# A change to a kernel

A Trainium2 kernel in raw Bass. Each change is traced through the code before it is run; then its result is given, and at the end why.

## The inputs

From the reference program:

~~~python
kernel_name = 'mk_xattn_ffn_d2_seqx_r8_8733a9'
~~~

The reference program's inputs, by name, type and shape:

~~~text
x: float32 [8, 128, 128]
ctx_1024: float32 [8, 128, 128]
L0_xattn_wqg: float32 [128]
L0_xattn_bqg: float32 [128]
L0_xattn_wkg: float32 [128]
L0_xattn_bkg: float32 [128]
L0_xattn_wvg: float32 [128]
L0_xattn_bvg: float32 [128]
L0_xattn_wql: float32 [128]
L0_xattn_bql: float32 [128]
L0_xattn_wkl: float32 [128]
L0_xattn_bkl: float32 [128]
L0_xattn_wvl: float32 [128]
L0_xattn_bvl: float32 [128]
L0_xattn_wp: float32 [128]
L0_xattn_bp: float32 [128]
L0_ffn_sim_matrix: float32 [128, 16]
L0_ffn_gates: float32 [16]
L0_ffn_q_proj: float32 [16, 128, 64]
L0_ffn_k_proj: float32 [16, 128, 64]
L0_ffn_v_proj: float32 [16, 128, 64]
L0_ffn_o_proj: float32 [16, 64, 128]
L1_xattn_Wk: float32 [128, 128]
L1_xattn_bk: float32 [128]
L1_xattn_Wq: float32 [128, 128]
L1_xattn_bq: float32 [128]
L1_xattn_Wc: float32 [128, 128]
L1_xattn_bc: float32 [128]
L1_ffn_Wg: float32 [128, 8]
L1_ffn_W1: float32 [8, 128, 176]
L1_ffn_W2: float32 [8, 128, 176]
L1_ffn_W3: float32 [8, 176, 128]
L1_ffn_Ws1: float32 [128, 352]
L1_ffn_Ws2: float32 [128, 352]
L1_ffn_Ws3: float32 [352, 128]
~~~

## The kernel

This version passes the check below. Parts that the changes do not touch are left out, as marked.

~~~python
import math
from contextlib import ExitStack
import concourse.bass as bass
from concourse import mybir
F32 = mybir.dt.float32
F32R = mybir.dt.float32r
BF16 = mybir.dt.bfloat16
I32 = mybir.dt.int32
U32 = mybir.dt.uint32
ALU = mybir.AluOpType
ACT = mybir.ActivationFunctionType
AX = mybir.AxisListType
NB = 8
T = 128
C = 128
H0, D0 = 4, 32
E0, HD = 16, 64
H1, D1 = 16, 8
E1, HID = 8, 176
HS = 2 * HID
HALF = NB // 2
EPS = 1e-5
NEG = -1e30
RUP = HS + E1 * HID
NSHARED = HS // 128
NROUTED = E1 * HID // 128
NCH = NSHARED + NROUTED + 1
S0_SCALE = C ** -0.5
A_SCALE = HD ** -0.5
S1_SCALE = D1 ** -0.5
Q3 = 4 * NB + 3
NU = 2 * NB
F4 = Q3 + 20
W4 = 14
LAST = F4 + 2 * NCH + 4
ON_POOL = 2 * NCH - 2
WQG, BQG, WQL, BQL, WVG, BVG, WVL, BVL, WP = range(9)
R_BP, R_BC, R_BK, R_BQ = range(4)
def bc(ap, axis, n):
    a = ap.unsqueeze(axis)
    shape = list(a.shape)
    shape[axis] = n
    return a.to_broadcast(shape)
def build(nc, x_d, ctx_d, ctxT_d, cols_d, rows_d, kv_d, wattn_d, wqkv_d, wo_d, wa_d, wb_d, wdn_d, wg_d, out_d):
    starts, ends = {}, {}
    with ExitStack() as ctx:
        def sb(name, shape, dt=F32):
            t = ctx.enter_context(nc.sbuf_tensor(name, shape, dt))
            ends[name] = nc.sbuf_base
            starts[name] = nc.sbuf_base - math.prod(shape[1:]) * mybir.dt.size(dt)
            return t
        def over(name, shape, dt, under, skip=0):
            at = starts[under] + skip
            assert at + math.prod(shape[1:]) * mybir.dt.size(dt) <= ends[under]
            return nc.alloc_sbuf_tensor_at(name, shape, dt, offset=at)
        def sem(name):
            return ctx.enter_context(nc.semaphore(name))
# ... lines 58 to 73 left out
        ident = sb("ident", [128, 128])
# ... lines 75 to 108 left out
        best = sb("best", [T, HALF, 8])
        where = sb("where", [T, HALF, 8], U32)
        wheref = sb("wheref", [T, HALF, 2])
        gin = sb("gin", [T, NB, E0])
        gex = sb("gex", [T, NB, E0])
        rw = sb("rw", [T, NB, E0])
        parts = sb("parts", [T, 2, 128], BF16)
        partsT = sb("partsT", [128, 2, T], BF16)
        rwT = sb("rwT", [HALF * E0, 2, T])
        wparts = sb("wparts", [T, NB, 128], BF16)
        wT = sb("wT", [128, NB * T], BF16)
        hm = sb("hm", [C, 2, E0, T])
        qk = sb("qk", [T, 2, 2 * HD])
        v2 = sb("v2", [T, 2, 2, HD])
        qkT = sb("qkT", [HD, 2, 2, T])
        s2 = sb("s2", [T, 2, T])
        mx2 = sb("mx2", [T, NB])
        nmx2 = sb("nmx2", [T, NB])
        den2 = sb("den2", [T, NB])
        rden2 = sb("rden2", [T, NB])
# ... lines 129 to 146 left out
        yq = sb("yq", [T, H1, D1])
        yT = sb("yT", [C, 2, T])
        vT = exT[:, 0, :, :].rearrange("p a n -> p (a n)").rearrange("p (v n) -> p v n", v=2)
        bd = exT[:, 1, :, :].rearrange("p a n -> p (a n)").rearrange("p (f v i n) -> p f v i n", f=2, v=2, i=HALF)
        early = mixT[:, :, :].rearrange("p r t -> p (r t)")
        sc = early[:, 0:512].rearrange("p (f v i e) -> p f v i e", f=2, v=2, i=HALF)
        sc2 = early[:, 512:1024].rearrange("p (f v i e) -> p f v i e", f=2, v=2, i=HALF)
        ff = hm[:, :, :, :].rearrange("p a e t -> p (a e t)").rearrange("p (k n) -> p k n", n=4 * T)
        gated, hid = ff[:, 0:2, :], ff[:, 2:4, :]
        outT = xna[:, :, :].rearrange("p b c -> p (b c)").rearrange("p (h n) -> p h n", h=2)
        x4hi = over("x4hi", [C, NB * T], F32R, "wqkv")
        x4lo = over("x4lo", [C, NB * T], F32R, "wqkv", 4 * NB * T)
        walo = over("walo", [C, RUP], F32R, "wa")
        wblo = over("wblo", [C, RUP], F32R, "wb")
        wdlo = over("wdlo", [128, NCH, C], F32R, "wdn")
        wahi = over("wahi", [C, RUP], F32R, "ksp")
        wbhi = over("wbhi", [C, RUP], F32R, "ksp", 4 * RUP)
        wdhi = sb("wdhi", [128, NCH, C], F32R)
        hparts = qs[:, :, :, :].rearrange("p b g t -> p (b g t)").rearrange("p (k n) -> p k n", n=4 * T)
# ... lines 166 to 168 left out
        rw_d = nc.dram_tensor("rw_rows", (NB * E0, T), F32, kind="Internal").ap()
        psum = ctx.enter_context(nc.psum_tensor("psum", [128, 8, 512], F32))
        PB = [psum[:, i, :] for i in (0, 4, 1, 5, 2, 6, 7, 3)]
# ... lines 172 to 212 left out
        yT_ready = sem("yT_ready"); c_ready = sem("c_ready"); x3_stats = sem("x3_stats")
        xn4_ready = sem("xn4_ready"); xn4T_ps = sem("xn4T_ps"); xn4T_ready = sem("xn4T_ready")
        rt_ps = sem("rt_ps"); rt_used = sem("rt_used"); rin_ready = sem("rin_ready"); rex_ready = sem("rex_ready")
        wparts_ready = sem("wparts_ready"); wT_ps = sem("wT_ps"); wT_ready = sem("wT_ready")
        up_ready = sem("up_ready"); gated_ready = sem("gated_ready"); prod_ready = sem("prod_ready")
        hid_ready = sem("hid_ready"); hhi_ready = sem("hhi_ready"); hlo_ready = sem("hlo_ready")
        x4hi_ready = sem("x4hi_ready"); x4lo_ready = sem("x4lo_ready")
        whi_ready = sem("whi_ready"); wlo_ready = sem("wlo_ready"); down_done = sem("down_done")
        out_ready = sem("out_ready"); stored = sem("stored")
        def bs(hf):
            return slice(HALF * hf, HALF * hf + HALF)
        def head_rows(h):
            return slice(D0 * h, D0 * h + D0)
        def chunk_rows(ch):
            return min(128, RUP - 128 * ch)
        def is_routed(k):
            return NSHARED <= k % NCH < NSHARED + NROUTED
        def n_routed(k):
            return NROUTED * (k // NCH) + min(max(k % NCH + 1 - NSHARED, 0), NROUTED)
        def routed_chunk(r):
            return (r - 1) // NROUTED * NCH + NSHARED + (r - 1) % NROUTED
        def rwm_of(b):
            return 0 if b in (1, 3, 5) else 1
        def rwm_turn(b):
            return (1, 1, 2, 2, 3, 3, 4, 5)[b]
        def tail(hf):
            return Q3 + 2 * (HALF * hf + HALF - 1) + 10
        def quarter(j):
            return slice(32 * j, 32 * j + 32)
        def score_bank(j):
            return 2 * (j % 2)
        def turned_score_bank(j):
            return 4 + 3 * (j % 2)
        def key_bank(hf):
            return 0 if hf else 5
        def turned_key_bank(b):
            return (6, 7, 7, 3, 7, 3, 7, 3)[b]
        def keys_of(hf):
            return slice(HALF * H1 * hf, HALF * H1 * hf + HALF * H1)
        def query_bank(b):
            return 7 if b < HALF else 6
        def router_bank(hf):
            return 5 if hf else 6
        def weights_in(hf):
            return tail(hf) + 6 + 3 * hf
        def b_read(eng, k):
            if is_routed(k):
                eng.wait_ge(prod_ready, n_routed(k))
            else:
                eng.wait_ge(hid_ready, k + 1)
        block = ctx.enter_context(nc.Block())
        @block.sync
        def _(sp):
            sp.dma_start(xr[:, bs(0), :], x_d[:, bs(0), :]).then_inc(ld_x[0], 16)
            sp.dma_start(cx[:, bs(0), :], ctx_d[:, bs(0), :]).then_inc(ld_ctx[0], 16)
            sp.dma_start(xr[:, bs(1), :], x_d[:, bs(1), :]).then_inc(ld_x[1], 16)
            sp.dma_start(cx[:, bs(1), :], ctx_d[:, bs(1), :]).then_inc(ld_ctx[1], 16)
            sp.dma_start(rowv[:, :], rows_d.partition_broadcast(128)).then_inc(ld_vec, 16)
            sp.dma_start(cxT[:, :], ctxT_d).then_inc(ld_ctxT, 16)
            sp.dma_start(wattn[:, :, :], wattn_d).then_inc(ld_attn, 16)
            sp.dma_start(wqkv[:, :, :], wqkv_d).then_inc(ld_qkv, 16)
            sp.dma_start(wo[:, :, :], wo_d).then_inc(ld_o, 16)
            sp.dma_start(wa[:, :], wa_d).then_inc(ld_up, 16)
            sp.dma_start(wb[:, :], wb_d).then_inc(ld_up, 16)
            sp.dma_start(wg[:, :], wg_d).then_inc(ld_up, 16)
            full = RUP // 128
            sp.dma_start(wdn[:, 0:full, :], wdn_d[0:full * 128, :].rearrange("(k p) c -> p k c", p=128)).then_inc(ld_dn, 16)
            sp.dma_start(wdn[0:RUP - full * 128, full, :], wdn_d[full * 128:RUP, :]).then_inc(ld_dn, 16)
            def store_rw(hf):
                rows_of = slice(HALF * E0 * hf, HALF * E0 * hf + HALF * E0)
                sp.wait_ge(rwT_ready, hf + 1)
                sp.dma_start(rw_d[rows_of, :], rwT[:, hf, :]).then_inc(rw_stored, 16)
                sp.wait_ge(rw_stored, 16 * (hf + 1))
            def load_rwb(b):
                if b < HALF:
                    sp.wait_ge(att_ready, 2)
                else:
                    sp.wait_ge(hm_ready, 4 * (b - 1))
                sp.dma_start(rwb[b % 2].rearrange("p e t -> p (e t)"),
                             rw_d[E0 * b:E0 * b + E0, :].rearrange("e t -> (e t)").partition_broadcast(128)).then_inc(ld_rwb[b % 2], 16)
            def load_rwm(b):
                if b >= 2:
                    sp.wait_ge(mix_ready, b if b == NB - 1 else b - 1)
                for j in range(2):
                    sp.dma_start(rwm[rwm_of(b)][HD * j:HD * j + HD, :, :],
                                 rw_d[E0 * b:E0 * b + E0, :].rearrange("(r j) t -> j r t", j=2)[j, :, :].partition_broadcast(HD)).then_inc(ld_rwm[rwm_of(b)], 16)
            store_rw(0)
            load_rwb(2)
            load_rwb(3)
            load_rwm(0)
            load_rwm(1)
            store_rw(1)
            for b in range(HALF, NB):
                load_rwb(b)
                load_rwm(b - 2)
            load_rwm(NB - 2)
            load_rwm(NB - 1)
            for hf in range(2):
                sp.wait_ge(out_ready, hf + 1)
                sp.dma_start(out_d[:, 512 * hf:512 * hf + 512], outT[:, hf, :]).then_inc(stored, 16)
            sp.wait_ge(stored, 32)
        @block.gpsimd
        def _(pool):
            steps = [0]
            def link(ins):
                steps[0] += 1
                ins.then_inc(pool_step, 1)
                pool.wait_ge(pool_step, steps[0])
            link(nc.gpsimd.memset(ident[:, :], 0.0))
            nc.gpsimd.affine_select(out=ident[:, :], in_=ident[:, :], compare_op=ALU.not_equal, fill=1.0, base=0,
# ... lines 323 to 325 left out
            def power(dst, src, signal):
                nc.gpsimd.tensor_tensor(dst, src, m16[:, 0:src.shape[1]], ALU.pow).then_inc(signal, 1)
            def rstd_of(n, k, b0, b1):
                pool.wait_ge(ve_ready, n)
                power(rstd[:, k, b0:b1], ve[:, k, b0:b1], rstd_ready)
# ... lines 331 to 340 left out
            for hf in range(2):
                rstd_of(3 + hf, 1, HALF * hf, HALF * hf + HALF)
                pool.wait_ge(hn_ready, hf + 1)
                power(rhn[:, bs(hf)], hn[:, bs(hf)], rhn_ready)
            nc.gpsimd.memset(wparts[:, :, :], 0.0).then_inc(zeroed, 1)
            nc.gpsimd.memset(msp[:, :, :], 0.0).then_inc(zeroed, 1)
            link(nc.gpsimd.memset(vm[:, :, :, :], 0.0))
            link(nc.gpsimd.memset(vm[:, :, :, D1:D1 + 1], 1.0))
            def fill_vm(b):
                if b >= 2:
                    pool.wait_ge(pv_done, b - 1)
                nc.gpsimd.tensor_copy(vm[:, b % 2, :, 0:D1], cx[:, b, :].rearrange("p (h i) -> p h i", i=D1)).then_inc(vm_ready, 1)
            def add_bc(b):
                pool.wait_ge(xn3_ready, b + 1)
                nc.gpsimd.tensor_tensor(xr[:, b, :], xr[:, b, :], rows[:, R_BC, :], ALU.add).then_inc(xbc_ready, 1)
            pool.wait_ge(ld_ctx[0], 16)
            pool.wait_ge(ld_ctx[1], 16)
            def low_part(dst, src, hi):
                return nc.gpsimd.tensor_tensor(dst, src, hi.bitcast(F32), ALU.subtract)
            def split_weights(ch):
                n = chunk_rows(ch)
                c = slice(128 * ch, 128 * ch + n)
                pool.wait_ge(whi_ready, ch + 1)
                low_part(walo[:, c], wa[:, c], wahi[:, c])
                low_part(wblo[:, c], wb[:, c], wbhi[:, c])
                low_part(wdlo[0:n, ch, :], wdn[0:n, ch, :], wdhi[0:n, ch, :]).then_inc(wlo_ready, 1)
            for b in range(NB):
                rstd_of(5 + b, 2, b, b + 1)
# ... lines 369 to 374 left out
            def split_x4(hf):
                cols4 = slice(512 * hf, 512 * hf + 512)
                pool.wait_ge(x4hi_ready, hf + 1)
                low_part(x4lo[:, cols4], xn4T[:, cols4], x4hi[:, cols4]).then_inc(x4lo_ready, 1)
            def split_hidden(k):
                n = chunk_rows(k % NCH)
                pool.wait_ge(hhi_ready, k + 1)
                if k >= 3:
                    pool.wait_ge(down_done, k - 2)
                low_part(hlo[0:n, k % 3, :], hid[0:n, k % 2, :], hhi[0:n, k % 3, :]).then_inc(hlo_ready, 1)
            for s in range(Q3, LAST):
                for b in range(NB):
# ... lines 387 to 396 left out
        def _(act):
            act.dma_start(colsim[:, :], cols_d).then_inc(ld_vec, 16)
            for h in range(H0):
                act.dma_start(kv[head_rows(h), :, :].rearrange("p v e -> p (v e)"), kv_d[h, :].partition_broadcast(D0)).then_inc(ld_vec, 16)
            act.wait_ge(ld_vec, 16 * 6)
            nc.scalar.activation(sgate[:, :], gates[:, :], ACT.Exp, scale=-1.0).then_inc(egate_ready, 1)
            def scaled_values(v, w, b):
                act.wait_ge(ld_ctxT, 16)
                nc.scalar.activation(vT[:, v, :], cxT[:, :], ACT.Identity, bias=cols[:, b:b + 1],
                                     scale=cols[:, w:w + 1]).then_inc(vT_ready, 1)
            def exp_channels(hf):
                act.wait_ge(sc_ready, hf + 1)
                nc.scalar.activation(sc2[:, hf, :, :, :], sc[:, hf, :, :, :], ACT.Exp, scale=S0_SCALE).then_inc(sce_ready, 1)
            def take_xn2T(hf):
                act.wait_ge(xn2T_ps, hf + 1)
                nc.scalar.activation(xn2T[:, bs(hf), :].rearrange("p b t -> p (b t)"), PB[6 + hf][:, :], ACT.Copy).then_inc(xn2T_ready, 1)
            def gate_exp(hf):
                act.wait_ge(gin_ready, hf + 1)
                nc.scalar.activation(gex[:, 0:HALF, :], gin[:, 0:HALF, :], ACT.Exp).then_inc(gex_ready, 1)
            def take_rwT(hf):
                act.wait_ge(rwT_ps, hf + 1)
                nc.scalar.activation(rwT[:, hf, :], PB[7 if hf else 2][0:HALF * E0, 0:T], ACT.Copy).then_inc(rwT_ready, 1)
            def high_keys(hf):
                act.wait_ge(kp_ready, hf + 1)
                nc.scalar.activation(ksp[:, keys_of(hf), 0:4:2, :].bitcast(F32R), bc(PB[key_bank(hf)][:, :].rearrange("p (h d) -> p h d", d=D1), 2, 2),
                                     ACT.Copy).then_inc(khi_ready, 1)
            def repeat_low_keys(hf):
                act.wait_ge(klo_ready, hf + 1)
                nc.scalar.activation(ksp[:, keys_of(hf), 3, :], ksp[:, keys_of(hf), 1, :], ACT.Copy).then_inc(ksp_ready, 1)
            def take_ks(b):
                act.wait_ge(ksT_ps, b + 1)
                nc.scalar.activation(ks[:, b, :, :].rearrange("p g t -> p (g t)"), PB[turned_key_bank(b)][:, :], ACT.Copy).then_inc(ks_ready, 1)
# ... lines 429 to 446 left out
            act.wait_ge(partsT_ps, 1)
            nc.scalar.activation(partsT[:, :, :].rearrange("p b t -> p (b t)"), PB[1][:, 0:T].bitcast(BF16), ACT.Copy).then_inc(partsT_ready, 1)
            def wide_marks():
                nc.scalar.activation(selw[:, :, :], bc(part8[:, :], 2, HID), ACT.Copy).then_inc(c_sel, 1)
                nc.scalar.activation(sel4[:, :, :], bc(part4[:, :], 2, 128), ACT.Copy).then_inc(c_sel, 1)
            def take_qkv(b):
                act.wait_ge(qkv_done, 4 * b + 4)
                if b >= 2:
                    act.wait_ge(aT_ps, b - 1)
                bank = PB[0 if b % 2 == 0 else 2]
                nc.scalar.activation(qk[:, b % 2, :], bank[:, 0:2 * HD], ACT.Copy)
                nc.scalar.activation(v2[:, b % 2, :, :], bc(bank[:, 2 * HD:3 * HD], 1, 2), ACT.Copy).then_inc(qk_ready, 1)
            def take_qkT(b):
                act.wait_ge(qkT_ps, b + 1)
                if b >= 2:
                    act.wait_ge(s2_ps, b - 1)
                nc.scalar.activation(qkT[:, b % 2, :, :].rearrange("p a t -> p (a t)"), PB[1][0:HD, 0:2 * T], ACT.Copy).then_inc(qkT_ready, 1)
            def exp2(b):
                act.wait_ge(s2_ready, b + 1)
                act.wait_ge(nmx_ready, b + 1)
                if b >= 2:
                    act.wait_ge(pT2_ps, b - 1)
                nc.scalar.activation(pn[:, b % 2, :], s2[:, b % 2, :], ACT.Exp, bias=nmx2[:, b:b + 1], scale=A_SCALE,
                                     accum_out=den2[:, b:b + 1]).then_inc(p2_ready, 1)
            def take_pT(b):
                act.wait_ge(pT2_ps, b + 1)
                if b >= 2:
                    act.wait_ge(aT_ps, b - 1)
                nc.scalar.activation(pT2[:, b % 2, :], PB[3][:, 0:T], ACT.Copy).then_inc(pT2_ready, 1)
            def take_aT(b):
                act.wait_ge(aT_ps, b + 1)
                if b >= 2:
                    act.wait_ge(mix_ready, b - 1)
                nc.scalar.activation(aT[:, b % 2, :], PB[3][:, 0:T], ACT.Copy).then_inc(aT_ready, 1)
            def take_xn3T(b):
                act.wait_ge(xn3T_ps, b + 1)
                if b >= 1:
                    act.wait_ge(qp_ready, b)
                nc.scalar.activation(xn3T[:, :], PB[query_bank(b)][:, 0:T], ACT.Copy).then_inc(xn3T_ready, 1)
            def take_qs(b):
                act.wait_ge(qsT_ps, b + 1)
                if b >= HALF:
                    act.wait_ge(mix_ready, NB - 2 if b < 6 else NB)
                nc.scalar.activation(qs[:, b, :, :].rearrange("p g t -> p (g t)"), PB[query_bank(b)][:, :], ACT.Copy).then_inc(qs_ready, 1)
            def exp3(h):
                b, p = h // 2, h % 2
                act.wait_ge(sT_ready, h + 1)
                if h == 0:
                    act.wait_ge(hm_ready, 4 * NB)
                if b >= 2:
                    act.wait_ge(pv_done, b - 1)
                nc.scalar.activation(exT[:, b % 2, 2 * p:2 * p + 2, :], turned_pair, ACT.Exp).then_inc(ex_ready, 1)
            def take_mT(b):
                act.wait_ge(mT_ps, b + 1)
                if b >= 2:
                    act.wait_ge(sT_ready, 2 * (b - 1))
                nc.scalar.activation(mT[:, b % 2, :], PB[1][:, 0:T], ACT.Copy).then_inc(mT_ready, 1)
            def take_y(b):
                act.wait_ge(pv_done, b + 1)
                if b >= 1:
                    act.wait_ge(z_ps, b)
                nc.scalar.activation(ysb[:, :, :].rearrange("p g t -> p (g t)"), PB[3][:, :], ACT.Copy).then_inc(y_ready, 1)
            def take_yT(b):
                act.wait_ge(yT_ps, b + 1)
                if b >= 2:
                    act.wait_ge(c_ready, b - 1)
                nc.scalar.activation(yT[:, b % 2, :], PB[1][:, T:2 * T], ACT.Copy).then_inc(yT_ready, 1)
            def take_x3(b):
                act.wait_ge(x3_stats, b + 1)
                nc.scalar.activation(xr[:, b, :], PB[5][:, 0:C], ACT.Copy).then_inc(x3_ready, 1)
            def take_xn4T(hf):
                act.wait_ge(xn4T_ps, hf + 1)
                nc.scalar.activation(xn4T[:, 512 * hf:512 * hf + 512], PB[router_bank(hf)][:, :], ACT.Copy).then_inc(xn4T_ready, 1)
                act.wait_ge(xn4T_ready, hf + 1)
                nc.scalar.activation(x4hi[:, 512 * hf:512 * hf + 512], xn4T[:, 512 * hf:512 * hf + 512], ACT.Copy).then_inc(x4hi_ready, 1)
            def high_weights(ch):
                n = chunk_rows(ch)
                c = slice(128 * ch, 128 * ch + n)
# ... lines 525 to 529 left out
                nc.scalar.activation(wbhi[:, c], wb[:, c], ACT.Copy)
                nc.scalar.activation(wdhi[0:n, ch, :], wdn[0:n, ch, :], ACT.Copy).then_inc(whi_ready, 1)
            def high_hidden(k):
                n = chunk_rows(k % NCH)
                act.wait_ge(hid_ready, k + 1)
                if k >= 3:
                    act.wait_ge(down_done, k - 2)
                nc.scalar.activation(hhi[0:n, k % 3, :], hid[0:n, k % 2, :], ACT.Copy).then_inc(hhi_ready, 1)
            def router_exp(hf):
                act.wait_ge(rin_ready, hf + 1)
                nc.scalar.activation(gex[:, 0:HALF, 0:E1], gin[:, 0:HALF, 0:E1], ACT.Exp).then_inc(rex_ready, 1)
            def take_wT(hf):
                act.wait_ge(wT_ps, hf + 1)
                nc.scalar.activation(wT[:, 512 * hf:512 * hf + 512], PB[router_bank(hf)][:, 0:256].bitcast(BF16), ACT.Copy).then_inc(wT_ready, 1)
            def silu(k):
                act.wait_ge(up_ready, k + 1)
                if k >= 2:
                    b_read(act, k - 2)
                n = chunk_rows(k % NCH)
                nc.scalar.activation(gated[0:n, k % 2, :], PB[0 if k % 2 == 0 else 2][0:n, :], ACT.Silu).then_inc(gated_ready, 1)
            def result(hf):
                act.wait_ge(down_done, NCH * (hf + 1))
                nc.scalar.activation(outT[:, hf, :], PB[5 if hf else 6][:, :], ACT.Copy).then_inc(out_ready, 1)
            for s in range(LAST):
                if s - F4 in (NCH + 3, 2 * NCH + 3):
# ... lines 555 to 605 left out
        def _(dve):
            steps = [0]
            def link(ins):
                steps[0] += 1
                ins.then_inc(dve_step, 1)
                dve.wait_ge(dve_step, steps[0])
            V = nc.vector
            def stats(k, b0, b1):
                for b in range(b0, b1):
                    ins = V.bn_stats(st[:, k, b, :], xr[:, b, :])
                link(ins)
                spread_of(k, b0, b1)
            def spread_of(k, b0, b1):
                for b in range(b0, b1):
                    ins = V.bn_aggr(mv[:, k, b, :], st[:, k, b, :])
                link(ins)
                V.tensor_scalar(ve[:, k, b0:b1], mv[:, k, b0:b1, 1], EPS, None, ALU.add).then_inc(ve_ready, 1)
            def normalise(dst, k, b0, b1, n, signal):
                dve.wait_ge(rstd_ready, n)
                for b in range(b0, b1):
                    ins = V.tensor_scalar(dst[:, b, :], xr[:, b, :], mv[:, k, b, 0:1], rstd[:, k, b:b + 1],
                                          ALU.subtract, ALU.mult)
                ins.then_inc(signal, 1)
            def eight_best(e):
                for i in range(HALF):
                    ins = V.max(best[:, i, :], lg[:, i, 0:e])
                link(ins)
            def places(e):
                for i in range(HALF):
                    ins = V.max_index(where[:, i, :], best[:, i, :], lg[:, i, 0:e])
                link(ins)
                link(V.tensor_copy(wheref[:, :, :], where[:, :, 0:2]))
            def two_best(e):
                a, b = f1[:, 0:HALF, 0:e], f2[:, 0:HALF, 0:e]
                V.tensor_tensor(a, bc(wheref[:, :, 0], 2, e), bc(order[:, 0:e], 1, HALF), ALU.is_equal)
                link(V.tensor_tensor(b, bc(wheref[:, :, 1], 2, e), bc(order[:, 0:e], 1, HALF), ALU.is_equal))
                link(V.tensor_tensor(a, a, b, ALU.add))
            def weigh(e, n, mask, p):
                link(V.tensor_tensor(p, gex[:, 0:n, 0:e], mask, ALU.mult))
                link(V.tensor_reduce(gv[:, 4, 0:n], p, AX.X, ALU.add))
                link(V.reciprocal(gv[:, 5, 0:n], gv[:, 4, 0:n]))
                return V.tensor_tensor(p, p, bc(gv[:, 5, 0:n], 2, e), ALU.mult)
            def three_parts(p, into, signal):
                n, e = p.shape[1], p.shape[2]
                left = ga[:, 0:n, 0:e]
                link(V.tensor_copy(into[0], p))
                link(V.tensor_tensor(left, p, into[0], ALU.subtract))
                link(V.tensor_copy(into[1], left))
                link(V.tensor_tensor(left, left, into[1], ALU.subtract))
                V.tensor_copy(into[2], left).then_inc(signal, 1)
            def prepare():
                dve.wait_ge(ld_vec, 16 * 6)
                dve.wait_ge(c_ones, 1)
                V.tensor_scalar(wp2[:, :], cols[:, WP:WP + 1], 2.0, None, ALU.mult)
                V.tensor_scalar(rows[:, R_BQ, :], rows[:, R_BQ, :], S1_SCALE, None, ALU.mult)
                V.tensor_scalar(kb[:, 0, :], kv[:, 1, :], float(T), None, ALU.mult)
                V.tensor_scalar(kb[:, 1, :], kv[:, 3, :], float(T), None, ALU.mult)
                V.tensor_tensor(sim2[:, :], sim, sim, ALU.mult).then_inc(sim2_ready, 1)
            def marks():
                dve.wait_ge(c_id, 1)
                V.tensor_reduce(part16[:, :], ident[:, 0:3 * E0].rearrange("p (m e) -> p e m", m=3), AX.X, ALU.add)
                V.tensor_reduce(part8[:, :], ident[:, 0:3 * E1].rearrange("p (m e) -> p e m", m=3), AX.X, ALU.add)
                V.tensor_reduce(part4[:, :], ident[:, :].rearrange("p (j a g) -> p g j a", j=4, a=8)[:, :, :, 0:2], AX.XY, ALU.add).then_inc(c_part, 1)
            def sim_norm():
                dve.wait_ge(simsum_ready, 1)
                V.tensor_scalar(sim2[:, :], PB[7][:, 0:E0], 1e-24, None, ALU.max).then_inc(ssq_ready, 1)
            def gate_levels():
                dve.wait_ge(egate_ready, 1)
                link(V.tensor_scalar(sgate[:, :], sgate[:, :], 1.0, None, ALU.add))
                V.reciprocal(sgate[:, :], sgate[:, :])
# ... lines 676 to 709 left out
            def low_keys(hf):
                dve.wait_ge(khi_ready, hf + 1)
                V.tensor_tensor(ksp[:, keys_of(hf), 1, :], PB[key_bank(hf)][:, :].rearrange("p (h d) -> p h d", d=D1),
                                ksp[:, keys_of(hf), 0, :], ALU.subtract).then_inc(klo_ready, 1)
            def channel_softmax(hf):
                w = sc[:, hf, :, :, :].rearrange("p v i e -> p (v i) e")
                e = sc2[:, hf, :, :, :].rearrange("p v i e -> p (v i) e")
                dve.wait_ge(zeroed, 1)
                dve.wait_ge(sce_ready, hf + 1)
                link(V.tensor_reduce(cs[:, hf, :], e, AX.X, ALU.add))
                link(V.reciprocal(cs[:, hf, :], cs[:, hf, :]))
                link(V.scalar_tensor_tensor(out=w, in0=e, scalar=wp2[:, 0:1], in1=bc(cs[:, hf, :], 2, D0), op0=ALU.mult, op1=ALU.mult))
            def turn_heads(hf):
                w = sc[:, hf, :, :, :].rearrange("p v i e -> p (v i) e")
                for h in range(H0):
                    r = head_rows(h)
                    ins = V.transpose(bd[r, hf, :, :, r].rearrange("p v i e -> p (v i) e"), w[r, :, :])
                ins.then_inc(bd_ready, 1)
            def after_channels(hf):
                dve.wait_ge(att_ready, hf + 1)
                x = xr[:, bs(hf), :].rearrange("p b c -> p (b c)")
                V.tensor_tensor(x, x, PB[4 + hf][:, :], ALU.add).then_inc(x1_ready, 1)
                dve.wait_ge(x1_ready, hf + 1)
                stats(1, HALF * hf, HALF * hf + HALF)
            def norms(hf):
                n = hn[:, bs(hf)]
                link(V.tensor_tensor(n, rstd[:, 1, bs(hf)], rstd[:, 1, bs(hf)], ALU.mult))
                link(V.scalar_tensor_tensor(out=n, in0=n, scalar=float(C), in1=mv[:, 1, bs(hf), 1], op0=ALU.mult, op1=ALU.mult))
                V.tensor_scalar(n, n, 1e-24, None, ALU.max).then_inc(hn_ready, 1)
# ... lines 739 to 789 left out
            dve.wait_ge(simr_ready, 1)
            V.tensor_tensor(simn[:, :], sim, sim2[:, :], ALU.mult).then_inc(simn_ready, 1)
            channel_scores(1, 2)
            gate_levels()
# ... lines 794 to 796 left out
            def scale_hidden(i):
                b, q = i // 4, i % 4
                if i >= 8:
                    dve.wait_ge(qkv_done, i - 7)
                if b < 2:
                    dve.wait_ge(rb_ready, i + 1)
                    weights = PB[4 if i % 2 == 0 else 6][:, :].rearrange("p (e t) -> p e t", e=4)
                else:
                    dve.wait_ge(ld_rwb[b % 2], 16 * (b // 2))
                    weights = rwb[b % 2][:, 4 * q:4 * q + 4, :]
                V.tensor_tensor(hm[:, b % 2, 4 * q:4 * q + 4, :], bc(xn2T[:, b, :], 1, 4), weights, ALU.mult).then_inc(hm_ready, 1)
            def split(src, dst, hi, lo):
                s4 = bc(src[:, :].rearrange("p (h d) -> p h d", d=D1), 2, 2)
                link(V.tensor_copy(dst[:, :, hi, :].bitcast(F32R), s4))
                return V.tensor_tensor(dst[:, :, lo, :], s4, dst[:, :, hi, :], ALU.subtract)
            def split_q(b):
                dve.wait_ge(qp_ready, b + 1)
                if b >= 1:
                    dve.wait_ge(qsT_ps, b)
                link(V.scalar_tensor_tensor(out=qf[:, :], in0=PB[query_bank(b)][:, 0:C], scalar=S1_SCALE, in1=rows[:, R_BQ, :],
                                            op0=ALU.mult, op1=ALU.add))
                split(qf, qsp, slice(0, 2), slice(2, 4)).then_inc(qsp_ready, 1)
            def softmax2_max(b):
                dve.wait_ge(s2_ps, b + 1)
                V.tensor_tensor_reduce(s2[:, b % 2, :], PB[1][:, 0:T], causal[:, :], 1.0, NEG, ALU.add, ALU.max,
                                       mx2[:, b:b + 1]).then_inc(s2_ready, 1)
                dve.wait_ge(s2_ready, b + 1)
                V.tensor_scalar(nmx2[:, b:b + 1], mx2[:, b:b + 1], -A_SCALE, None, ALU.mult).then_inc(nmx_ready, 1)
            def softmax2_norm(b):
                dve.wait_ge(p2_ready, b + 1)
                link(V.reciprocal(rden2[:, b:b + 1], den2[:, b:b + 1]))
                V.tensor_scalar(pn[:, b % 2, :], pn[:, b % 2, :], rden2[:, b:b + 1], None, ALU.mult).then_inc(pn_ready, 1)
            def mix(b):
                dve.wait_ge(ld_rwm[rwm_of(b)], 32 * rwm_turn(b))
                dve.wait_ge(aT_ready, b + 1)
                if b >= 1:
                    dve.wait_ge(o_ready, b)
                V.tensor_tensor(mixT[:, :, :], bc(aT[:, b % 2, :], 1, E0 // 2), rwm[rwm_of(b)][:, :, :], ALU.mult).then_inc(mix_ready, 1)
            def after_mixture(b):
                dve.wait_ge(o_ready, b + 1)
                V.tensor_tensor(xr[:, b, :], xr[:, b, :], PB[5][:, 0:C], ALU.add).then_inc(x2_ready, 1)
                dve.wait_ge(x2_ready, b + 1)
                stats(2, b, b + 1)
            def softmax3(h):
                b, p = h // 2, h % 2
                dve.wait_ge(s3_ready, h + 1)
                if b >= 2:
                    dve.wait_ge(msp_ready, b - 1)
                V.tensor_reduce(negm[:, b % 2, 2 * p:2 * p + 2, :], score_pair.rearrange("p j (g k) -> p j g k", g=4),
                                AX.X, ALU.max, negate=True).then_inc(mx3_ready, 1)
            def split_m(b):
                if b == 0:
                    dve.wait_ge(zeroed, 4)
                else:
                    dve.wait_ge(mT_ps, b)
                dve.wait_ge(mx3_ready, 2 * b + 2)
                link(V.tensor_copy(msp[:, :, 0:4].bitcast(F32R), negm[:, b % 2, :, :]))
                V.tensor_tensor(msp[:, :, 4:8], negm[:, b % 2, :, :], msp[:, :, 0:4], ALU.subtract).then_inc(msp_ready, 1)
            def divide(b):
                dve.wait_ge(z_ps, b + 1)
                bank = PB[3][:, :].rearrange("p (h c) -> p h c", c=32)
                link(V.reciprocal(ry[:, :], bank[:, :, D1]))
                if b >= 1:
                    dve.wait_ge(yT_ps, b)
                V.tensor_tensor(yq[:, :, :], bank[:, :, 0:D1], bc(ry[:, :], 2, D1), ALU.mult).then_inc(z_used, 1)
            def after_attention(b):
                dve.wait_ge(c_ready, b + 1)
                V.bn_stats(st[:, 3, b, :], PB[5][:, 0:C]).then_inc(x3_stats, 1)
                dve.wait_ge(x3_stats, b + 1)
                spread_of(3, b, b + 1)
            def route(hf, step):
                if step == 0:
                    dve.wait_ge(rt_ps, hf + 1)
                    V.tensor_copy(lg[:, 0:HALF, 0:E1], PB[router_bank(hf)][:, 0:HALF * E1].rearrange("p (b e) -> p b e", e=E1)).then_inc(rt_used, 1)
                    dve.wait_ge(rt_used, hf + 1)
                    eight_best(E1)
                    V.tensor_tensor(gin[:, 0:HALF, 0:E1], lg[:, 0:HALF, 0:E1], bc(best[:, :, 0], 2, E1), ALU.subtract).then_inc(rin_ready, 1)
                if step == 1:
                    places(E1)
                if step == 2:
                    two_best(E1)
            def route_weights(hf, step):
                if step == 0:
                    dve.wait_ge(rex_ready, hf + 1)
                    link(weigh(E1, HALF, f1[:, 0:HALF, 0:E1], rw[:, 0:HALF, 0:E1]))
                if step == 1:
                    dve.wait_ge(zeroed, 3)
                    three_parts(rw[:, 0:HALF, 0:E1], [wparts[:, bs(hf), E1 * j:E1 * j + E1] for j in range(3)], wparts_ready)
            def hidden(k):
                ch = k % NCH
                n = chunk_rows(ch)
                bank = PB[7 if k % 2 == 0 else 1][0:n, :]
                dve.wait_ge(gated_ready, k + 1)
                if k >= 2:
                    dve.wait_ge(hlo_ready, k - 1)
                if not is_routed(k):
                    V.tensor_tensor(hid[0:n, k % 2, :], gated[0:n, k % 2, :], bank, ALU.mult).then_inc(hid_ready, 1)
                    return
                V.tensor_tensor(hid[:, k % 2, :], gated[:, k % 2, :], bank, ALU.mult).then_inc(prod_ready, 1)
                dve.wait_ge(prod_ready, n_routed(k))
                V.tensor_tensor(hid[:, k % 2, :], hid[:, k % 2, :], PB[3 if n_routed(k) % 2 == 1 else 4][:, :], ALU.mult).then_inc(hid_ready, 1)
            def low_hidden(k):
                n = chunk_rows(k % NCH)
                dve.wait_ge(hhi_ready, k + 1)
                dve.wait_ge(down_done, k - 2)
                dve.wait_ge(hlo_ready, k)
                V.tensor_tensor(hlo[0:n, k % 3, :], hid[0:n, k % 2, :], hhi[0:n, k % 3, :].bitcast(F32), ALU.subtract).then_inc(hlo_ready, 1)
            scale_hidden(0)
            scale_hidden(1)
            dve.wait_ge(c_pool, 3)
# ... lines 907 to 954 left out
        def _(pe):
# ... lines 956 to 958 left out
            def sum_keys(hf):
                pe.wait_ge(ld_ctx[hf], 16)
                for i in range(HALF):
                    b = HALF * hf + i
                    for h in range(H0):
                        r = head_rows(h)
                        last = mm(PB[1 + 2 * hf][r, D0 * i:D0 * i + D0], ones[:, 0:D0], cx[:, b, r], start=True, stop=True)
                last.then_inc(k1_ready, 1)
            def sum_queries(hf):
                pe.wait_ge(xn1_ready, hf + 1)
                for i in range(HALF):
                    b = HALF * hf + i
                    for h in range(H0):
                        r = head_rows(h)
                        mm(PB[2 * hf][r, D0 * i:D0 * i + D0], xna[:, b, r], cx[:, b, r], start=True, stop=True)
                        last = mm(PB[2 * hf][r, HALF * D0 + i:HALF * D0 + i + 1], xna[:, b, r], ones[:, 0:1], start=True, stop=True)
                last.then_inc(s_ready, 1)
            def add_rows(bank, r):
                pe.wait_ge(ld_vec, 16 * 6)
                pe.wait_ge(c_id, 1)
                mm(bank[:, :], ident[:, :], bc(rows[:, r, :], 1, HALF), start=True, stop=False)
# ... lines 980 to 1003 left out
            def attend_channels(hf):
                pe.wait_ge(bd_ready, hf + 1)
                for i in range(HALF):
                    b = HALF * hf + i
                    for v in range(2):
                        last = mm(PB[4 + hf][:, C * i:C * i + C], vT[:, v, T * b:T * b + T], bd[:, hf, v, i, :],
                                  start=False, stop=(v == 1 and i == HALF - 1))
                last.then_inc(att_ready, 1)
            def turn_x2(hf):
                pe.wait_ge(ks_ready, 7 if hf else 1)
                pe.wait_ge(xn2_ready, hf + 1)
                for i in range(HALF):
                    last = tr(PB[6 + hf][:, T * i:T * i + T], xnb[:, HALF * hf + i, :], ident[:, :])
                last.then_inc(xn2T_ps, 1)
# ... lines 1018 to 1026 left out
            def turn_rw(hf):
                if hf:
                    pe.wait_ge(xn2T_ready, 2)
                else:
                    pe.wait_ge(s_used, 2)
                pe.wait_ge(rw_ready, hf + 1)
                tr(PB[7 if hf else 2][0:HALF * E0, 0:T], rw[:, bs(hf), :].rearrange("p b e -> p (b e)"), ident[:, :]).then_inc(rwT_ps, 1)
# ... lines 1034 to 1085 left out
            def turn_qk(b):
                if b >= 1:
                    pe.wait_ge(s2_ready, b)
                else:
                    pe.wait_ge(partsT_ready, 1)
                pe.wait_ge(qk_ready, b + 1)
                tr(PB[1][0:HD, 0:T], qk[:, b % 2, 0:HD], ident[:, :])
                tr(PB[1][0:HD, T:2 * T], qk[:, b % 2, HD:2 * HD], ident[:, :]).then_inc(qkT_ps, 1)
            def scores2(b):
                pe.wait_ge(qkT_ready, b + 1)
                mm(PB[1][:, 0:T], qkT[:, b % 2, 0, :], qkT[:, b % 2, 1, :], start=True, stop=True).then_inc(s2_ps, 1)
            def turn_p(b):
                if b >= 1:
                    pe.wait_ge(aT_ready, b)
                else:
                    pe.wait_ge(ks_ready, NB)
                pe.wait_ge(pn_ready, b + 1)
                tr(PB[3][:, 0:T], pn[:, b % 2, :], ident[:, :]).then_inc(pT2_ps, 1)
            def attend2(b):
                pe.wait_ge(pT2_ready, b + 1)
                mm(PB[3][:, 0:T], v2[:, b % 2, :, :].rearrange("p j d -> p (j d)"), pT2[:, b % 2, :], start=True, stop=True).then_inc(aT_ps, 1)
# ... lines 1107 to 1116 left out
            def turn_x3(b):
                if b == 0:
                    pe.wait_ge(rwT_ready, 2)
                elif b == HALF:
                    pe.wait_ge(hm_ready, 4 * NB)
                else:
                    pe.wait_ge(qs_ready, b)
                pe.wait_ge(xn3_ready, b + 1)
                tr(PB[query_bank(b)][:, 0:T], xna[:, b, :], ident[:, :]).then_inc(xn3T_ps, 1)
            def project_q(b):
                pe.wait_ge(xn3T_ready, b + 1)
                mm(PB[query_bank(b)][:, 0:C], xn3T[:, :], wattn[:, 1, :], start=True, stop=True).then_inc(qp_ready, 1)
            def turn_q(b):
                pe.wait_ge(qsp_ready, b + 1)
                for g in range(4):
                    last = tr(PB[query_bank(b)][:, T * g:T * g + T], qsp[:, 4 * g:4 * g + 4, :, :].rearrange("p j a d -> p (j a d)"), ident[:, :])
                last.then_inc(qsT_ps, 1)
# ... lines 1134 to 1145 left out
            def turn_m(b):
                if b == 0:
                    pe.wait_ge(s2_ready, NB)
                else:
                    pe.wait_ge(mT_ready, b)
                pe.wait_ge(msp_ready, b + 1)
                tr(PB[1][:, 0:T], msp[:, :, :].rearrange("p j c -> p (j c)"), ident[:, :]).then_inc(mT_ps, 1)
            def turned_scores(h):
                b, p = h // 2, h % 2
# ... lines 1155 to 1179 left out
            def turn_y(b):
                pe.wait_ge(y_ready, b + 1)
                for g in range(4):
                    last = tr(PB[3][:, T * g:T * g + T], ysb[:, g, :], ident[:, :])
                last.then_inc(z_ps, 1)
            def turn_divided(b):
                if b >= 1:
                    pe.wait_ge(yT_ready, b)
                pe.wait_ge(z_used, b + 1)
                tr(PB[1][:, T:2 * T], yq[:, :, :].rearrange("p h d -> p (h d)"), ident[:, :]).then_inc(yT_ps, 1)
            def bring_x(b):
                if b == 0:
                    pe.wait_ge(x2_ready, NB)
                else:
                    pe.wait_ge(x3_ready, b)
                pe.wait_ge(xbc_ready, b + 1)
                mm(PB[5][:, 0:C], ident[:, :], xr[:, b, :], start=True, stop=False)
            def project_c(b):
                pe.wait_ge(yT_ready, b + 1)
                mm(PB[5][:, 0:C], yT[:, b % 2, :], wattn[:, 2, :], start=False, stop=True).then_inc(c_ready, 1)
# ... lines 1200 to 1208 left out
            def router(hf):
                pe.wait_ge(xn4T_ready, hf + 1)
                if hf == 0:
                    pe.wait_ge(ld_up, 48)
                for i in range(HALF):
                    b = HALF * hf + i
                    last = mm(PB[router_bank(hf)][:, E1 * i:E1 * i + E1], xn4T[:, T * b:T * b + T], wg[:, :], start=True, stop=True)
                last.then_inc(rt_ps, 1)
            def turn_w(hf):
                pe.wait_ge(rt_used, hf + 1)
                pe.wait_ge(wparts_ready, hf + 1)
                for i in range(HALF):
                    last = tr(PB[router_bank(hf)][:, 0:256].bitcast(BF16)[:, T * i:T * i + T], wparts[:, HALF * hf + i, :], identb[:, :])
                last.then_inc(wT_ps, 1)
            def up(k):
                hf, ch = k // NCH, k % NCH
                n = chunk_rows(ch)
                c0 = 128 * ch
                cols4 = slice(512 * hf, 512 * hf + 512)
                def three(bank, hi, lo):
                    for j, (w, x) in enumerate(((hi, x4hi), (hi, x4lo), (lo, x4hi))):
                        last = mm(bank[0:n, :], w[:, c0:c0 + n], x[:, cols4], start=(j == 0), stop=(j == 2))
                    return last
# ... lines 1232 to 1236 left out
                        pe.wait_ge(yT_ready, NB)
                else:
                    pe.wait_ge(gated_ready, k - 1)
                    b_read(pe, k - 2)
                pe.wait_ge(x4lo_ready, hf + 1)
                if hf == 0:
                    pe.wait_ge(wlo_ready, ch + 1)
                three(PB[0 if k % 2 == 0 else 2], wahi, walo)
                last = three(PB[7 if k % 2 == 0 else 1], wbhi, wblo)
                if is_routed(k):
                    r = n_routed(k)
                    if r == 1:
                        pe.wait_ge(z_used, NB)
                    if r >= 3:
                        pe.wait_ge(hid_ready, routed_chunk(r - 2) + 1)
                    pe.wait_ge(wT_ready, hf + 1)
                    last = mm(PB[3 if r % 2 == 1 else 4][:, :], selw[:, :, :].rearrange("p e j -> p (e j)")[:, c0 - 128 * NSHARED:c0 - 128 * NSHARED + 128],
                              wT[:, 512 * hf:512 * hf + 512], start=True, stop=True)
                last.then_inc(up_ready, 1)
            def down(k):
                hf, ch = k // NCH, k % NCH
                n = chunk_rows(ch)
                bank = PB[5 if hf else 6]
                pe.wait_ge(hhi_ready, k + 1)
                if ch == 0:
                    pe.wait_ge(wT_ready, hf + 1)
                for j, (w, h) in enumerate(((wdhi, hhi), (wdlo, hhi), (wdhi, hlo))):
                    if j == 2:
                        pe.wait_ge(hlo_ready, k + 1)
                    last = mm(bank[:, :], w[0:n, ch, :], h[0:n, k % 3, :], start=(ch == 0 and j == 0), stop=(ch == NCH - 1 and j == 2))
                last.then_inc(down_done, 1)
                if ch == 0:
                    pe.wait_ge(x3_ready, HALF * (hf + 1))
                    for i in range(HALF):
                        mm(bank[:, T * i:T * i + T], xr[:, HALF * hf + i, :], ident[:, :], start=False, stop=False)
# ... lines 1272 to 1332 left out
def kernel(**inputs):
# ... lines 1334 to 1358 left out
    for name, v in laid.items():
        v = np.ascontiguousarray(v)
        arrays[f"{name}_dram"] = v
        args.append(nc.dram_tensor(f"{name}_dram", v.shape, mybir.dt.from_np(v.dtype), kind="ExternalInput").ap())
    out = nc.dram_tensor("out_dram", (C, NB * T), F32, kind="ExternalOutput").ap()
# ... lines 1364 to 1367 left out
~~~

## The check

Each version is built for the chip and then run in the instruction-level simulator with its race detector on. The run must end, and the outputs must be finite and agree with the reference within bounds. A version can fail by a data race, a semaphore race, a deadlock, NaN or inf, wrong values, a read of memory that it has not written, or a refusal by the build. The simulator fills memory that was never written with NaN and refuses most reads of bytes that still belong to an earlier tile.

## Change 1, to the kernel above

~~~diff
--- before.py
+++ after.py
@@ -34,6 +34,7 @@
 W4 = 14
 LAST = F4 + 2 * NCH + 4
 ON_POOL = 2 * NCH - 2
+BY_PE = 3
 WQG, BQG, WQL, BQL, WVG, BVG, WVL, BVL, WP = range(9)
 R_BP, R_BC, R_BK, R_BQ = range(4)
 def bc(ap, axis, n):
@@ -115,8 +116,8 @@
         parts = sb("parts", [T, 2, 128], BF16)
         partsT = sb("partsT", [128, 2, T], BF16)
         rwT = sb("rwT", [HALF * E0, 2, T])
-        wparts = sb("wparts", [T, NB, 128], BF16)
-        wT = sb("wT", [128, NB * T], BF16)
+        wparts = sb("wparts", [T, HALF, 128], BF16)
+        wT = sb("wT", [128, HALF * T], BF16)
         hm = sb("hm", [C, 2, E0, T])
         qk = sb("qk", [T, 2, 2 * HD])
         v2 = sb("v2", [T, 2, 2, HD])
@@ -153,6 +154,10 @@
         sc2 = early[:, 512:1024].rearrange("p (f v i e) -> p f v i e", f=2, v=2, i=HALF)
         ff = hm[:, :, :, :].rearrange("p a e t -> p (a e t)").rearrange("p (k n) -> p k n", n=4 * T)
         gated, hid = ff[:, 0:2, :], ff[:, 2:4, :]
+        ww = ff[:, 4:8, :]
+        ww_d = nc.dram_tensor("ww_rows", (2 * E1, HALF * T), F32, kind="Internal").ap()
+        wwT = sb("wwT", [E1 * HALF, 2, T])
+        rww = sb("rww", [T, E1, HALF])
         outT = xna[:, :, :].rearrange("p b c -> p (b c)").rearrange("p (h n) -> p h n", h=2)
         x4hi = over("x4hi", [C, NB * T], F32R, "wqkv")
         x4lo = over("x4lo", [C, NB * T], F32R, "wqkv", 4 * NB * T)
@@ -219,6 +224,8 @@
         x4hi_ready = sem("x4hi_ready"); x4lo_ready = sem("x4lo_ready")
         whi_ready = sem("whi_ready"); wlo_ready = sem("wlo_ready"); down_done = sem("down_done")
         out_ready = sem("out_ready"); stored = sem("stored")
+        ww_ready = sem("ww_ready"); wwT_ps = sem("wwT_ps"); wwT_ready = sem("wwT_ready"); ww_stored = sem("ww_stored")
+        ld_ww = [sem(f"ld_ww{i}") for i in range(4)]
         def bs(hf):
             return slice(HALF * hf, HALF * hf + HALF)
         def head_rows(h):
@@ -229,6 +236,14 @@
             return NSHARED <= k % NCH < NSHARED + NROUTED
         def n_routed(k):
             return NROUTED * (k // NCH) + min(max(k % NCH + 1 - NSHARED, 0), NROUTED)
+        def experts_of(r):
+            u = 128 * ((r - 1) % NROUTED)
+            while u < 128 * ((r - 1) % NROUTED) + 128:
+                n = min(HID - u % HID, 128 - u % 128)
+                yield u // HID, u % 128, n
+                u += n
+        def ww_loaded(r):
+            return 16 * sum(len(list(experts_of(i))) for i in range(BY_PE + 1, r + 1) if i % 4 == r % 4)
         def routed_chunk(r):
             return (r - 1) // NROUTED * NCH + NSHARED + (r - 1) % NROUTED
         def rwm_of(b):
@@ -254,7 +269,7 @@
         def router_bank(hf):
             return 5 if hf else 6
         def weights_in(hf):
-            return tail(hf) + 6 + 3 * hf
+            return tail(hf) + 6
         def b_read(eng, k):
             if is_routed(k):
                 eng.wait_ge(prod_ready, n_routed(k))
@@ -307,9 +322,30 @@
                 load_rwm(b - 2)
             load_rwm(NB - 2)
             load_rwm(NB - 1)
-            for hf in range(2):
+            def store_ww(hf):
+                sp.wait_ge(wwT_ready, hf + 1)
+                sp.dma_start(ww_d[E1 * hf:E1 * hf + E1, :].rearrange("e (b t) -> (e b) t", t=T), wwT[:, hf, :]).then_inc(ww_stored, 16)
+                sp.wait_ge(ww_stored, 16 * (hf + 1))
+            def load_ww(r):
+                if r > BY_PE + 4:
+                    sp.wait_ge(hid_ready, routed_chunk(r - 4) + 1)
+                else:
+                    sp.wait_ge(qkv_done, 4 * NB)
+                for e, p, n in experts_of(r):
+                    sp.dma_start(ww[p:p + n, r % 4, :], ww_d[E1 * ((r - 1) // NROUTED) + e, :].partition_broadcast(n)).then_inc(ld_ww[r % 4], 16)
+            def store_out(hf):
                 sp.wait_ge(out_ready, hf + 1)
                 sp.dma_start(out_d[:, 512 * hf:512 * hf + 512], outT[:, hf, :]).then_inc(stored, 16)
+            store_ww(0)
+            for r in range(BY_PE + 1, NROUTED + 1):
+                load_ww(r)
+            store_ww(1)
+            for r in range(NROUTED + 1, NROUTED + 5):
+                load_ww(r)
+            store_out(0)
+            for r in range(NROUTED + 5, 2 * NROUTED + 1):
+                load_ww(r)
+            store_out(1)
             sp.wait_ge(stored, 32)
         @block.gpsimd
         def _(pool):
@@ -539,8 +575,12 @@
                 act.wait_ge(rin_ready, hf + 1)
                 nc.scalar.activation(gex[:, 0:HALF, 0:E1], gin[:, 0:HALF, 0:E1], ACT.Exp).then_inc(rex_ready, 1)
             def take_wT(hf):
-                act.wait_ge(wT_ps, hf + 1)
-                nc.scalar.activation(wT[:, 512 * hf:512 * hf + 512], PB[router_bank(hf)][:, 0:256].bitcast(BF16), ACT.Copy).then_inc(wT_ready, 1)
+                if hf == 0:
+                    act.wait_ge(wT_ps, 1)
+                act.wait_ge(wwT_ps, hf + 1)
+                nc.scalar.activation(wwT[:, hf, :], PB[router_bank(hf)][0:E1 * HALF, 256:256 + T], ACT.Copy).then_inc(wwT_ready, 1)
+                if hf == 0:
+                    nc.scalar.activation(wT[:, :], PB[router_bank(hf)][:, 0:256].bitcast(BF16), ACT.Copy).then_inc(wT_ready, 1)
             def silu(k):
                 act.wait_ge(up_ready, k + 1)
                 if k >= 2:
@@ -879,9 +919,13 @@
                 if step == 0:
                     dve.wait_ge(rex_ready, hf + 1)
                     link(weigh(E1, HALF, f1[:, 0:HALF, 0:E1], rw[:, 0:HALF, 0:E1]))
-                if step == 1:
+                    if hf:
+                        dve.wait_ge(wwT_ps, 1)
+                    V.tensor_copy(rww[:, :, :].rearrange("p e b -> p b e"), rw[:, 0:HALF, 0:E1]).then_inc(ww_ready, 1)
+                if step == 1 and hf == 0:
+                    dve.wait_ge(ww_ready, 1)
                     dve.wait_ge(zeroed, 3)
-                    three_parts(rw[:, 0:HALF, 0:E1], [wparts[:, bs(hf), E1 * j:E1 * j + E1] for j in range(3)], wparts_ready)
+                    three_parts(rw[:, 0:HALF, 0:E1], [wparts[:, :, E1 * j:E1 * j + E1] for j in range(3)], wparts_ready)
             def hidden(k):
                 ch = k % NCH
                 n = chunk_rows(ch)
@@ -894,7 +938,12 @@
                     return
                 V.tensor_tensor(hid[:, k % 2, :], gated[:, k % 2, :], bank, ALU.mult).then_inc(prod_ready, 1)
                 dve.wait_ge(prod_ready, n_routed(k))
-                V.tensor_tensor(hid[:, k % 2, :], hid[:, k % 2, :], PB[3 if n_routed(k) % 2 == 1 else 4][:, :], ALU.mult).then_inc(hid_ready, 1)
+                if n_routed(k) <= BY_PE:
+                    weights = PB[3 if n_routed(k) % 2 == 1 else 4][:, :]
+                else:
+                    dve.wait_ge(ld_ww[n_routed(k) % 4], ww_loaded(n_routed(k)))
+                    weights = ww[:, n_routed(k) % 4, :]
+                V.tensor_tensor(hid[:, k % 2, :], hid[:, k % 2, :], weights, ALU.mult).then_inc(hid_ready, 1)
             def low_hidden(k):
                 n = chunk_rows(k % NCH)
                 dve.wait_ge(hhi_ready, k + 1)
@@ -1216,6 +1265,10 @@
                 last.then_inc(rt_ps, 1)
             def turn_w(hf):
                 pe.wait_ge(rt_used, hf + 1)
+                pe.wait_ge(ww_ready, hf + 1)
+                tr(PB[router_bank(hf)][0:E1 * HALF, 256:256 + T], rww[:, :, :].rearrange("p e b -> p (e b)"), ident[:, :]).then_inc(wwT_ps, 1)
+                if hf:
+                    return
                 pe.wait_ge(wparts_ready, hf + 1)
                 for i in range(HALF):
                     last = tr(PB[router_bank(hf)][:, 0:256].bitcast(BF16)[:, T * i:T * i + T], wparts[:, HALF * hf + i, :], identb[:, :])
@@ -1243,13 +1296,13 @@
                     pe.wait_ge(wlo_ready, ch + 1)
                 three(PB[0 if k % 2 == 0 else 2], wahi, walo)
                 last = three(PB[7 if k % 2 == 0 else 1], wbhi, wblo)
-                if is_routed(k):
+                if is_routed(k) and n_routed(k) <= BY_PE:
                     r = n_routed(k)
                     if r == 1:
                         pe.wait_ge(z_used, NB)
                     if r >= 3:
                         pe.wait_ge(hid_ready, routed_chunk(r - 2) + 1)
-                    pe.wait_ge(wT_ready, hf + 1)
+                    pe.wait_ge(wT_ready, 1)
                     last = mm(PB[3 if r % 2 == 1 else 4][:, :], selw[:, :, :].rearrange("p e j -> p (e j)")[:, c0 - 128 * NSHARED:c0 - 128 * NSHARED + 128],
                               wT[:, 512 * hf:512 * hf + 512], start=True, stop=True)
                 last.then_inc(up_ready, 1)
@@ -1258,8 +1311,10 @@
                 n = chunk_rows(ch)
                 bank = PB[5 if hf else 6]
                 pe.wait_ge(hhi_ready, k + 1)
-                if ch == 0:
-                    pe.wait_ge(wT_ready, hf + 1)
+                if k == 0:
+                    pe.wait_ge(wT_ready, 1)
+                if k == NCH:
+                    pe.wait_ge(wwT_ready, 2)
                 for j, (w, h) in enumerate(((wdhi, hhi), (wdlo, hhi), (wdhi, hlo))):
                     if j == 2:
                         pe.wait_ge(hlo_ready, k + 1)
~~~

### Trace

1. Hunks in order.
   - `BY_PE = 3` is added.
   - `wparts` becomes [T, 4, 128] and `wT` [128, 512], both BF16.
   - `ww` names `ff[:, 4:8, :]`. DRAM `ww_d` is (16, 512), `wwT` is [32, 2, 128], `rww` is [128, 8, 4].
   - Semaphores `ww_ready`, `wwT_ps`, `wwT_ready`, `ww_stored` and four `ld_ww` are added, with helpers `experts_of` and `ww_loaded`.
   - `weights_in(1)` loses its extra 3.
   - sync: `store_ww`, `load_ww` and `store_out` interleaved.
   - ACT: `take_wT` copies `wwT`, and `wT` only for half 0.
   - DVE: `route_weights` fills `rww`; `hidden` reads `ww` for routed number above 3.
   - PE: `turn_w` transposes `rww`; `up` and `down` change their waits.

2. Constants. HS = 352, RUP = 1760, NSHARED = 2, NROUTED = 11, NCH = 14. Routed chunks are k = 2..12 (r = 1..11) and 16..26 (r = 12..22). Chunk 13 has 96 rows.

3. Space. `wparts` and `wT` each drop 1024 bytes per partition. `wwT` adds 1024 and `rww` adds 128. The total falls by 896 bytes, so there is no space problem. Eight semaphores are added; the full list is not printed, and the Trainium skill puts the limit at 256.

4. Does any code still index the removed halves? `turn_w` reads `wparts[:, HALF * hf + i, :]` only after `if hf: return`, so indices are 0..3. `up` reads `wT[:, 512 * hf:...]` only for r <= 3, which is hf = 0. `three_parts` writes only under `hf == 0`. The memset covers the whole smaller tile. Closed.

5. `experts_of` by hand. r = 4: u = 384, expert 2, n = min(144, 128) = 128, one piece (2, 0, 128). r = 5: u = 512 gives (2, 0, 16), then u = 528 gives (3, 16, 112). r = 11: u = 1280, expert 7 starts at 1232, n = 128, one piece. r = 12 restarts at u = 0: (0, 0, 128). r = 22 matches r = 11. Every slot's 128 partitions are written, and the expert number equals the u // HID that `selw` encodes.

6. Layout. `rww` seen as "p b e" takes `rw[:, 0:4, 0:8]`, both [128, 4, 8]. Flattened as (e b) and transposed it lands in partition 4e + b, 128 columns. The store views `ww_d` as "(e b) t": strides 512 and 128 with count 4 merge to one stride, 32 rows. Row e then holds column 128b + t, exactly the column order of `hid`. The load source is [n, 512] against `ww[p:p + n, slot, :]`, [n, 512]. Values agree.

7. Transpose in PSUM. Output `[0:32, 256:384]` is fp32; the BF16 transposes use fp32 words 0..255. They are disjoint within one 2 KiB bank. The logits in words 0..31 have been read, since PE waits `rt_used`. Can ACT read the bank while PE writes it? For hf = 0, ACT waits both `wT_ps` 1 and `wwT_ps` 1; for hf = 1 only one transpose exists and `wwT_ps` 2 covers it. The next PE use is `down(0)` on `PB[6]`, held by `wT_ready` 1, which comes from the second of two ACT reads, and ACT is strict FIFO. `down(14)` on `PB[5]` is held by `wwT_ready` 2. Each starts with start=True, so written bits left by transposes do not matter. Closed.

8. `rww` reuse. PE reads it in `turn_w(0)`; DVE's second write waits `wwT_ps` 1. `turn_w(hf)` waits `ww_ready` hf + 1. The `rw` source is linked before the copy, and the `ww_ready` 1 wait plus the links after `three_parts`' two reads of `rw` precede the half-1 overwrite. `wwT` has a slot per half. No hazard.

9. `ww` over the second half of `hm` (floats 2048..4095, the b-odd slot). The last readers printed or implied are the projections counted by `qkv_done`; `take_qkv` shows four per sample, so 32 is the last. Loads 4..7 wait `qkv_done` 32. `gated` and `hid` take ff 0:4, disjoint. Declarations at 129 to 146 and 166 to 168 are left out; no other printed alias touches `hm`.

10. Slot ring. r = 8 reuses slot 0 and waits `hid_ready` routed_chunk(4) + 1 = 6, raised by the DVE multiply that read slot 0. r = 15 waits chunk(11) + 1 = 13. r = 16 waits chunk(12) + 1 = 17. r = 22 waits chunk(18) + 1 = 23. Each is the reader of that slot.

11. DMA counts. r = 4 on `ld_ww[0]`: target 16. r = 5 on `ld_ww[1]`: two pieces, target 32. Two DMAs in flight share the semaphore, which the Trainium skill's DMA page warns about for partial counts. Here the target is the full sum through r, and the r + 4 increments come only after DVE has passed the wait and raised `hid_ready`. No other increment can meet it. Closed.

12. DRAM. The `ww_d` loads come after sync waits `ww_stored` 16 or 32, so the skill's rule of waiting for the first DMA's full completion holds. Halves use different rows.

13. Can sync block in a cycle? Loads 8..11 need `hid_ready` up to 9, whose chunks (r up to 7) are already loaded. `store_ww(1)` needs `take_wT(1)`. Loads 12..15 need up to 13, with r <= 11 loaded. `store_out(0)` needs `out_ready` 1, hence `down_done` 14. Load 16 then serves `hidden(20)`; the printed ACT test places half 0's result at stage F4 + 17, before that chunk's later work. No cycle among these.

14. Schedule. tail(0) = Q3 + 16, tail(1) = Q3 + 24, F4 = Q3 + 20. `weights_in(0)` is F4 + 2, unchanged, ahead of `hidden(5)`. `weights_in(1)` moves from F4 + 13 to F4 + 10. Could PE block there on `ww_ready` 2 while DVE needs `up` first? `ww_ready` now comes from step 0, earlier than `three_parts` in step 1, which fits the shift. The DVE stage list at 907 to 954 is left out, so the exact stage is unconfirmed. `down(14)` and load 12 come later than F4 + 10, so they wait behind it safely.

15. `up` without its third part: `last` is the final matmul into `PB[7]` or `PB[1]`, and `up_ready` is raised once. r = 3 still waits for `hid_ready` of r = 1. `hidden` reads `PB[3]` or `PB[4]` only for r <= 3, and SBUF `ww` otherwise; operands are legal for DVE.

16. Weighing. No printed fault was found. The riskiest access is the load into `ww` slots over `hm`, closed by `sp.wait_ge(qkv_done, 4 * NB)` and `sp.wait_ge(hid_ready, routed_chunk(r - 4) + 1)`. The remaining risk is a deadlock from the moved stage of `turn_w(1)`. The forecast is a pass.

Verdict before the run: it passes the check (chance of passing: 80 in 100).

### Result

The version passed the check.

## Why change 1 passed

A near version failed with a data race:

~~~text
PsumBankConflict: PSUM bank conflict (core 0): Activation READ(psum) and the earlier PE WRITE(psum) both use PSUM bank 7, partitions 0-31, and nothing orders them: the earlier instruction is PE instruction #1090 and engine Activation is only synchronized with PE instructions through #1086.
Prior Instruction I-3476 :  PE Matmult out=[dt.bfloat16@psum_set+7552:[[8192, 128], [1, 128]]] in=[dt.bfloat16@identb_set:[[128, 128], [1, 128]], dt.bfloat16@wparts_set+384:[[512, 128], [1, 128]]] start_tensor_calc=True stop_tensor_calc=True is_transpose=True tile_size=(128, 128) tile_position=(0, 0)  update:S[wT_ps]++1
[cut]
~~~

From that version to this one:

~~~diff
--- before.py
+++ after.py
@@ -576,8 +576,9 @@
                 nc.scalar.activation(gex[:, 0:HALF, 0:E1], gin[:, 0:HALF, 0:E1], ACT.Exp).then_inc(rex_ready, 1)
             def take_wT(hf):
+                if hf == 0:
+                    act.wait_ge(wT_ps, 1)
                 act.wait_ge(wwT_ps, hf + 1)
                 nc.scalar.activation(wwT[:, hf, :], PB[router_bank(hf)][0:E1 * HALF, 256:256 + T], ACT.Copy).then_inc(wwT_ready, 1)
                 if hf == 0:
-                    act.wait_ge(wT_ps, 1)
                     nc.scalar.activation(wT[:, :], PB[router_bank(hf)][:, 0:256].bitcast(BF16), ACT.Copy).then_inc(wT_ready, 1)
             def silu(k):
~~~

The easiest place to break is `PB[router_bank(0)]`, which is `PB[6]`, bank 7. `turn_w(0)` first puts the fp32 transpose of `rww` into columns 256 to 383 and raises `wwT_ps`. It then puts four BF16 transposes of `wparts` into words 0 to 255 of the same bank and raises `wT_ps` on the last.

`take_wT(0)` reads rows 0 to 31 of that bank. The words are disjoint, but the PSUM page gives the rule per bank and 32-partition quadrant, whatever the columns. `act.wait_ge(wT_ps, 1)`, now ahead of both copies, keeps ACT out until the last transpose is done.

In the near version that wait stood between the copies, so the copy to `wwT` waited only for `wwT_ps`. The message matches: ACT is synchronized through #1086, and the unordered write is #1090, four instructions on, reading `wparts_set+384`, the i = 3 transpose that updates `wT_ps`. Its bank is 7, partitions 0-31.

Half 1 needs no such wait, because `turn_w(1)` returns after its one transpose.

The trace in hindsight. The forecast was right. Step 7 decided it: it asked whether ACT could read the bank while PE writes, and closed that with both waits for half 0 and the single transpose for half 1. Its numbers recount. Step 16 named the `ww` load as the riskiest access, whereas the near version failed at the bank of step 7. Step 9 rested in part on left-out declarations. Step 13's place for chunk 20's work and step 14's claim that `down(14)` and load 12 come after the moved stage rested on left-out schedule lines; the pass settles the deadlock doubt for the simulator. It settles nothing about the chip.

To carry over. When a second transpose is packed into a PSUM bank and its result is evacuated separately, check that each read waits for the last PE write to that bank and quadrant, or that the later PE write waits for the read, even where the columns are disjoint.
